# A change to a kernel

A Trainium2 kernel in raw Bass. Each change is traced through the code before it is run; then its result is given, and at the end why.

## The inputs

From the reference program:

~~~python
kernel_name = 'mk_dlrm_tower_d1_rec_r8_3ad142'
~~~

The reference program's inputs, by name, type and shape:

~~~text
dense_ctx: float32 [512, 16]
ids: int32 [512, 39]
tbl_0: float32 [12500, 16]
tbl_1: float32 [1250, 16]
tbl_2: float32 [1250, 16]
tbl_3: float32 [1250, 16]
tbl_4: float32 [12500, 16]
tbl_5: float32 [1000, 16]
tbl_6: float32 [12500, 16]
tbl_7: float32 [12500, 16]
tbl_8: float32 [1000, 16]
tbl_9: float32 [1000, 16]
tbl_10: float32 [125000, 16]
tbl_11: float32 [12500, 16]
tbl_12: float32 [1250, 16]
tbl_13: float32 [1250, 16]
tbl_14: float32 [1250, 16]
tbl_15: float32 [1000, 16]
tbl_16: float32 [1250, 16]
tbl_17: float32 [12500, 16]
tbl_18: float32 [12500, 16]
tbl_19: float32 [1000, 16]
tbl_20: float32 [1250, 16]
tbl_21: float32 [12500, 16]
tbl_22: float32 [1250, 16]
tbl_23: float32 [1000, 16]
tbl_24: float32 [12500, 16]
tbl_25: float32 [125000, 16]
tbl_26: float32 [125000, 16]
tbl_27: float32 [125000, 16]
tbl_28: float32 [1000, 16]
tbl_29: float32 [1250, 16]
tbl_30: float32 [1250, 16]
tbl_31: float32 [12500, 16]
tbl_32: float32 [1000, 16]
tbl_33: float32 [12500, 16]
tbl_34: float32 [1000, 16]
tbl_35: float32 [125000, 16]
tbl_36: float32 [1000, 16]
tbl_37: float32 [125000, 16]
tbl_38: float32 [12500, 16]
W_top1: float32 [272, 512]
b_top1: float32 [512]
W_top2: float32 [512, 256]
b_top2: float32 [256]
W_top3: float32 [256, 1]
L0_rec_W0: float32 [128, 1521, 1]
L0_rec_W1: float32 [128, 4992, 1]
~~~

## The kernel

This version passes the check below. Parts that the changes do not touch are left out, as marked.

~~~python
from contextlib import ExitStack
import numpy as np
import concourse.bass as bass
from concourse import mybir
F32 = mybir.dt.float32
BF16 = mybir.dt.bfloat16
I32 = mybir.dt.int32
U32 = mybir.dt.uint32
ALU = mybir.AluOpType
ACT = mybir.ActivationFunctionType
P = 128
BATCH = 512
FIELDS = 39
DIM = 16
HID = 128
DENSE = 16
TOP1 = 512
TOP2 = 256
BTILES = BATCH // P
BLOCKS = 3
ROWS = BLOCKS * FIELDS
PLAIN = (0, 3, 6, 9)
FANS = (9, 21)
TILES = ((0, 0, 3), (0, 1, 3), (0, 2, 3), (0, 3, 3), (1, 3, 3), (1, 2, 3), (1, 1, 2))
NT = len(TILES)
def covered_differences():
    out = []
    for fan, plain, blocks in TILES:
# ... lines 29 to 33 left out
CHUNKS = 4
PART = P // CHUNKS
COLS = PART * DIM
STEPS = BTILES * CHUNKS
TURNED = PLAIN[-1] + ROWS
assert FANS[-1] + BLOCKS - 1 + FIELDS <= TURNED <= P
GROUPS = 4
TILES_R = 4
SHARE = 2
RTILE = P // TILES_R
# ... lines 44 to 46 left out
PAIR_RING = 14
# ... lines 48 to 54 left out
LOOK_TILES = 2
LOOK = LOOK_TILES * P
# ... lines 57 to 59 left out
def image_at(f):
    return DIM * (8 * min(f, SMALL8) + DEEP * max(f - SMALL8, 0))
IMAGE = image_at(SMALL)
IMAGE8 = image_at(SMALL8)
SPREADS = tuple((f, min(f + 4, SMALL)) for f in range(0, SMALL, 4))
LOOKUPS = ((0, 4), (4, 8), (8, 10), (10, 13), (13, 16), (16, 19), (19, 21))
NS = len(SPREADS)
NL = len(LOOKUPS)
# ... lines 68 to 79 stand in the diff
    with ExitStack() as ctx:
        def sb(name, shape, dt=F32):
            return ctx.enter_context(nc.sbuf_tensor(name, shape, dt))
        def bank(name):
            return ctx.enter_context(nc.psum_tensor(name, [P, 512], F32))
        def sem(name):
            return ctx.enter_context(nc.semaphore(name))
        MADE = len(PLAIN) - 1 + len(FANS)
# ... lines 88 to 93 stand in the diff
        stacks = sb("stacks", [P, 2, MADE, COLS])
        pairs = sb("pairs", [P, PAIR_RING, COLS])
        w0_t = sb("w0_t", [P, NT, P])
        w1_t = sb("w1_t", [P, FIELDS, P])
        h1_rows = sb("h1_rows", [P, 2, GROUPS, P])
        own = sb("own", [P, SHARE])
        x_diag = sb("x_diag", [P, 2, CHUNKS * GROUPS, XF, SHARE])
# ... lines 101 to 109 left out
        high_i = sb("high_i", [P, LOOK_TILES, SMALL], I32)
        high_f = sb("high_f", [P, LOOK_TILES, SMALL])
        mask = sb("mask", [P, LOOK_TILES, SMALL, DEEP])
        image_sb = sb("image_sb", [P, IMAGE])
        chosen = sb("chosen", [P, 2, 512])
        w0_a = sb("w0_a", [ROWS, NT, P])
# ... lines 116 to 121 stand in the diff
        wt3_sb = sb("wt3_sb", [P, TOP2 // P])
        b1_sb = sb("b1_sb", [P, TOP1 // P])
        b2_sb = sb("b2_sb", [P, TOP2 // P])
# ... lines 125 to 130 stand in the diff
        T = bank("turn_bank")
        L = [bank("layer1_bank0"), bank("layer1_bank1")]
        G = [bank(f"gram_bank{i}") for i in range(TILES_R)]
# ... lines 134 to 146 stand in the diff
        counts_done = sem("counts_done")
        counts_kept = sem("counts_kept")
        low_done = sem("low_done")
# ... lines 150 to 154 left out
        onehot_done = sem("onehot_done")
        looked_up = sem("looked_up")
        chosen_done = sem("chosen_done")
        selected = sem("selected")
        w0_kept = sem("w0_kept")
# ... lines 160 to 162 left out
        x_turned_done = sem("x_turned_done")
        ident_doubled = sem("ident_doubled")
        fan_picked = sem("fan_picked")
# ... lines 166 to 171 stand in the diff
        xcols_turned = sem("xcols_turned")
        xdiag_kept = sem("xdiag_kept")
        rows_kept = sem("rows_kept")
        gram_done = sem("gram_done")
        gram_kept_act = sem("gram_kept_act")
        gram_kept_dve = sem("gram_kept_dve")
        z2_done = sem("z2_done")
        z2_kept = sem("z2_kept")
        top1_done = sem("top1_done")
        top1_kept = sem("top1_kept")
        top2_done = sem("top2_done")
        top2_kept = sem("top2_kept")
        y_done = sem("y_done")
# ... lines 185 to 199 stand in the diff
        def fan_stack(fan, s, rows):
# ... lines 201 to 214 stand in the diff
            return (G[1], G[2])[m][:, 0:P]
# ... lines 216 to 242 stand in the diff
                    sp.wait_ge(pair_formed, NT * (s - 1))
                def make_fan(fan):
                    for j in range(BLOCKS):
                        first = FANS[fan] + j
                        sp.dma_start(fan_stack(fan, s, slice(j * FIELDS, (j + 1) * FIELDS)),
                                     turned_cols(t, c, slice(first, first + FIELDS))
# ... lines 249 to 258 stand in the diff
                make_stacks(s)
            sp.wait_ge(y_kept, BTILES)
            sp.dma_start(out, y_sb[:]).then_inc(y_out, 16)
            sp.wait_ge(y_out, 16)
        @block.gpsimd
        def _(pool):
# ... lines 265 to 271 left out
            for t in range(BTILES):
                if t >= 2:
                    pool.wait_ge(x_turned_done, CHUNKS * (t - 1))
# ... lines 275 to 280 left out
        def _(act):
# ... lines 282 to 284 left out
            def repeat_fields(t):
                act.wait_ge(x_landed[t], 16 * gathered(t))
                if t < LOOK_TILES:
                    act.wait_ge(selected, NL * (t + 1))
                again = FIELDS * DIM
                nc.scalar.activation(x2[:, t % 2, 2 * again:3 * again], x2[:, t % 2, 0:again], ACT.Copy
                                     ).then_inc(x2_done, 1)
            def keep_first_quarter(r):
                act.wait_ge(x_turned_done, r + 1)
                to = x_turned[0:TURNED, 0, 0:COLS].rearrange("p (b d) -> p b d", d=DIM)
                nc.scalar.activation(to[:, :, 4 * r:4 * r + 4],
                                     FIRST[r][0:TURNED, :].rearrange("p (d b) -> p b d", b=P)[:, 0:PART, :],
                                     ACT.Copy).then_inc(x_first, 1)
            def keep_other_quarters(r):
                if r == 2:
                    act.wait_ge(x_first, CHUNKS)
                to = x_turned[0:TURNED, 0, COLS:CHUNKS * COLS].rearrange("p (b d) -> p b d", d=DIM)
# ... lines 302 to 313 stand in the diff
                if t == 0:
                    act.wait_ge(own_done, 1)
                if t >= 2:
                    act.wait_ge(gram_done, CHUNKS * (t - 1))
                g0 = half * 2 * GROUPS
# ... lines 319 to 325 stand in the diff
                if s == 0:
                    for g in range(GROUPS):
                        last = nc.scalar.activation(h1_rows[:, 0, g, :], SIDE[g][:, 0:P], ACT.Copy)
                    last.then_inc(rows_kept, 1)
# ... lines 330 to 332 left out
                nc.scalar.activation(h1_rows[:, s % 2, :, :], L[s % 2][:].rearrange("p (g q) -> p g q", q=HID),
                                     ACT.Copy).then_inc(rows_kept, 1)
            def keep_gram(s):
                t, c = divmod(s, CHUNKS)
                act.wait_ge(gram_done, s + 1)
                if t and c == 0:
                    act.wait_ge(top1_done, t)
                for i in range(0, TILES_R // 2):
                    nc.scalar.activation(gram_blocks[:, c, i, :, :],
                                         G[i][:, 0:BANK_COLS].rearrange("p (g n) -> p g n", n=SLAB),
                                         ACT.Copy).then_inc(gram_kept_act, 1)
            def keep_z2(t):
# ... lines 345 to 360 stand in the diff
                    nc.scalar.activation(hid2[:, m, :], top2_bank(t, m), ACT.Relu,
                                         bias=b2_sb[:, m:m + 1]).then_inc(top2_kept, 1)
# ... lines 363 to 373 stand in the diff
                    if c and g == 0:
                        keep_rows(s - 1)
                    if s == 1 and g in COLS0_AT:
                        keep_xdiag(0, COLS0_AT.index(g))
                    if c and g == gram_at(s):
                        keep_gram(s - 1)
                    if t and c == 0:
                        if g == 0:
                            keep_z2(t - 1)
                        if g == TOP1_AT:
# ... lines 384 to 399 stand in the diff
                        keep_xdiag(t + 1, 1)
            last = BTILES - 1
            keep_z2(last)
            keep_top1(last)
            keep_top2(last)
            keep_y(last)
        @block.vector
        def _(dve):
            dve.wait_ge(ident_done, 1)
            nc.vector.tensor_reduce(own[:], ident[:].rearrange("p (i b d) -> p b i d", b=SHARE, d=DIM),
                                    mybir.AxisListType.XY, ALU.add).then_inc(own_done, 1)
# ... lines 411 to 429 left out
            def mark_rows(t, i):
                f0, f1 = SPREADS[i]
                dve.wait_ge(spread_done, NS * t + i + 1)
                nc.vector.tensor_scalar(
                    onehot[:, f0:f1, t * P:(t + 1) * P],
                    spread_bank(t, i)[:, 0:(f1 - f0) * P].rearrange("p (f b) -> p f b", b=P),
                    row_f[:, 0:1], None, ALU.is_equal).then_inc(onehot_done, 1)
            def select(t, l):
                f0, f1 = LOOKUPS[l]
                n, k = f1 - f0, depth(f0)
                at = NL * t + l
                dve.wait_ge(looked_up, at + 1)
                dve.wait_ge(mask_done, t + 1)
                if at >= 2:
                    dve.wait_ge(selected, at - 1)
                to = chosen[:, at % 2, 0:n * DIM * k].rearrange("p (f d k) -> p f d k", d=DIM, k=k)
                nc.vector.tensor_tensor(
                    to, lookup_bank(t, l)[:, 0:n * DIM * k].rearrange("p (f d k) -> p f d k", d=DIM, k=k),
                    mask[:, t, f0:f1, 0:k].unsqueeze(2).broadcast_to([P, n, DIM, k]),
                    ALU.mult).then_inc(chosen_done, 1)
                dve.wait_ge(chosen_done, at + 1)
                nc.vector.tensor_reduce(
                    x2[:, t, (LARGE + f0) * DIM:(LARGE + f1) * DIM].rearrange("p (f d) -> p f d", d=DIM), to,
                    mybir.AxisListType.X, ALU.add).then_inc(selected, 1)
            def repeat_fields(t):
                dve.wait_ge(x_landed[t], 16 * gathered(t))
                if t < LOOK_TILES:
                    dve.wait_ge(selected, NL * (t + 1))
                again = FIELDS * DIM
                rest = TURNED * DIM - 3 * again
                nc.vector.tensor_copy(x2[:, t % 2, again:2 * again], x2[:, t % 2, 0:again]).then_inc(x2_done, 1)
                nc.vector.tensor_copy(x2[:, t % 2, 3 * again:3 * again + rest], x2[:, t % 2, 0:rest]
                                      ).then_inc(x2_done, 1)
            def keep_first_quarter(r):
                dve.wait_ge(x_turned_done, r + 1)
                to = x_turned[0:TURNED, 0, 0:COLS].rearrange("p (b d) -> p b d", d=DIM)
                nc.vector.tensor_copy(to[:, :, 4 * r:4 * r + 4],
                                      FIRST[r][0:TURNED, :].rearrange("p (d b) -> p b d", b=P)[:, 0:PART, :]
                                      ).then_inc(x_first, 1)
            def form_pairs(s, n):
# ... lines 470 to 492 stand in the diff
                if t and c == 0:
                    dve.wait_ge(top1_done, t)
                for i in range(TILES_R // 2, TILES_R):
# ... lines 496 to 511 stand in the diff
                    nc.vector.tensor_copy(x_diag[:, slot, :, FIELDS, b],
                                          own[:, b:b + 1].to_broadcast([P, CHUNKS * GROUPS])).then_inc(ones_done, 1)
            for i in range(2):
                nc.vector.tensor_copy(ident_twice[:, i * FIELDS:(i + 1) * FIELDS], ident[0:FIELDS, 0:FIELDS]
                                      ).then_inc(ident_doubled, 1)
            dve.wait_ge(ident_doubled, 2)
            for fan in range(len(FANS)):
                first = ident_twice[:, FANS[fan]:FANS[fan] + 1]
                window = bass.AP(tensor=first.tensor, offset=first.offset,
# ... lines 521 to 545 stand in the diff
                at = NS * t + i
                if at == 0:
                    pe.wait_ge(low_kept, 2)
                if at >= 2:
                    pe.wait_ge(onehot_done, at - 1)
                f0, f1 = SPREADS[i]
                for f in range(f0, f1):
                    last = nc.tensor.matmul(spread_bank(t, i)[:, (f - f0) * P:(f - f0 + 1) * P],
                                            ident16[:, f:f + 1].broadcast_to([SMALL, P]),
                                            low16[:, t * P:(t + 1) * P], start=True, stop=True)
                last.then_inc(spread_done, 1)
            def look_up(t, l):
                at = NL * t + l
# ... lines 559 to 565 stand in the diff
                for f in range(f0, f1):
                    last = nc.tensor.matmul(lookup_bank(t, l)[:, (f - f0) * each:(f - f0 + 1) * each],
                                            onehot[:, f, t * P:(t + 1) * P],
                                            image_sb[:, image_at(f):image_at(f) + each], start=True, stop=True)
                last.then_inc(looked_up, 1)
            def turn_x(t, r):
                if r == 0:
                    pe.wait_ge(x2_done, 3 * (t + 1))
                if t == 0:
# ... lines 575 to 601 stand in the diff
                    pe.wait_ge(pair_formed, n + 1)
                    for g in range(GROUPS):
# ... lines 604 to 612 stand in the diff
                        pe.wait_ge(pair_formed, pair_at(s, n) + 1)
                    last = nc.tensor.matmul(L[s % 2][:, g * P:(g + 1) * P],
                                            pairs[0:rows, pair_slot(s, n), g * P:(g + 1) * P], w0_t[0:rows, n, :],
                                            start=(n == 0), stop=(n == NT - 1))
# ... lines 617 to 632 stand in the diff
            def form_gram(s):
                t, c = divmod(s, CHUNKS)
                pe.wait_ge(rows_kept, s + 1)
                if c == 0:
# ... lines 637 to 642 stand in the diff
                for g in range(GROUPS):
                    for i in range(TILES_R):
                        rows = slice(i * RTILE, (i + 1) * RTILE)
                        last = nc.tensor.matmul(
# ... lines 647 to 696 stand in the diff
                for j in range(M2):
                    last = nc.tensor.matmul(y_bank(t), wt3_sb[:, j:j + 1], hid2[:, j, :],
                                            start=(j == 0), stop=(j == M2 - 1))
                last.then_inc(y_done, 1)
            for i in range(NS):
                spread(0, i)
            for l in range(NL):
# ... lines 704 to 719 stand in the diff
                        turn_xcols(0, COLS0_AT.index(g))
                    if c and g == gram_at(s):
                        form_gram(s - 1)
                    if t and c == 0:
                        if g == TOP1_AT:
# ... lines 725 to 746 stand in the diff
def kernel(**inputs):
    import concourse.bacc as _bacc
# ... lines 749 to 754 left out
    order = list(FIELD_ORDER)
    all_ids = np.asarray(inputs["ids"])[:, order]
    ids = dram("ids", all_ids.reshape(BTILES, P, FIELDS).transpose(1, 0, 2), I32)
# ... lines 758 to 767 left out
    dense = dram("dense", np.asarray(inputs["dense_ctx"]).T)
    w0 = np.asarray(inputs["L0_rec_W0"]).reshape(HID, FIELDS, FIELDS)[:, order][:, :, order]
    w0_parts = np.zeros((2, ROWS, NT, HID), np.float32)
    for n, (fan, plain, blocks) in enumerate(TILES):
# ... lines 772 to 779 left out
    w1 = dram("w1", np.asarray(inputs["L0_rec_W1"]).reshape(HID, FIELDS, HID)[:, order].transpose(2, 1, 0))
    wt1 = dram("wt1", inputs["W_top1"])
    b1 = dram("b1", np.asarray(inputs["b_top1"]).reshape(TOP1 // P, P).T)
# ... lines 783 to 789 left out
~~~

## The check

Each version is built for the chip and then run in the instruction-level simulator with its race detector on. The run must end, and the outputs must be finite and agree with the reference within bounds. A version can fail by a data race, a semaphore race, a deadlock, NaN or inf, wrong values, a read of memory that it has not written, or a refusal by the build. The simulator fills memory that was never written with NaN and refuses most reads of bytes that still belong to an earlier tile.

## Change 1, to the kernel above

~~~diff
--- before.py
+++ after.py
@@ -68,12 +68,13 @@
 def spreads_for(l):
     return next(i + 1 for i, (f0, f1) in enumerate(SPREADS) if f1 >= LOOKUPS[l][1])
 COLS0_AT = (1, 2)
-TURN_AT = (1, 2, 3)
 TOP1_AT = 1
-TOP2_AT = 2
-Y_AT = 3
-Z2_SPLIT = 10
+TOP2_AT = 3
 DVE_GRAM_AT = 3
+DVE_TOP1_AT = 5
+LOOK_EARLY = 2
+LOOK_LATE = {(0, 1): (2,), (0, 2): (3,), (1, 6): (4, 5, 6)}
+PLAIN_ACT = (1, 2, 3)
 def gram_at(s):
     return 3 if s == 1 else 1
 def build(nc, ids, ids_small, tables, image, dense, w0a, w0b, w1, wt1, b1, wt2, b2, wt3, out):
@@ -88,6 +89,7 @@
         idx = sb("idx", [P, BTILES, FIELDS], I32)
         x2 = sb("x2", [P, 2, TURNED * DIM])
         fan_pick = sb("fan_pick", [FIELDS, len(FANS), ROWS])
+        plain_pick = sb("plain_pick", [FIELDS, ROWS])
         ident_twice = sb("ident_twice", [FIELDS, 2 * FIELDS])
         ident = sb("ident", [P, P])
         x_turned = sb("x_turned", [P, 2, CHUNKS * COLS])
@@ -116,6 +118,8 @@
         w0_b = sb("w0_b", [ROWS, NT, P])
         z2_sb = sb("z2_sb", [P, P])
         dense_t = sb("dense_t", [DENSE, BATCH])
+        dense_part = sb("dense_part", [P, TOP1 // P, BATCH])
+        hid1_sum = sb("hid1_sum", [P, TOP1 // P, P])
         wt1_z = sb("wt1_z", [P, 2, TOP1])
         wt1_d = sb("wt1_d", [DENSE, TOP1])
         wt2_sb = sb("wt2_sb", [P, TOP1 // P, TOP2])
@@ -125,6 +129,7 @@
         hid1 = sb("hid1", [P, TOP1 // P, P])
         hid2 = sb("hid2", [P, TOP2 // P, P])
         y_sb = sb("y_sb", [1, BATCH])
+        pre_sum = stacks[:, 0, 0, :].rearrange("p (m b) -> p m b", b=P)
         onehot = lookup_space[:].rearrange("p (f b) -> p f b", b=LOOK)
         gram_blocks = lookup_space[:, 0:P * XF].rearrange("p (c g i n) -> p c i g n", c=CHUNKS, g=GROUPS, n=SLAB)
         gram = lookup_space[:, 0:P * XF].rearrange("p (k f b) -> p k f b", f=XF, b=SHARE)
@@ -134,13 +139,17 @@
         Z = bank("tower_bank")
         FIRST = (T, G[0], G[1], G[2])
         FAN_BANKS = (G[3], Z)
+        PLAIN_BANK = L[1]
         SIDE = (L[0], T, G[0], G[1])
+        ROUNDS = (T, L[0], Z, L[1])
+        DENSE_BANKS = (T, Z)
         ids_in = sem("ids_in")
         small_ids_in = sem("small_ids_in")
         image_in = sem("image_in")
         w0_in = sem("w0_in")
         w1_in = sem("w1_in")
         small_in = sem("small_in")
+        dense_in = sem("dense_in")
         x_landed = [sem(f"x_landed{t}") for t in range(BTILES)]
         ident_zero = sem("ident_zero")
         ident_done = sem("ident_done")
@@ -166,6 +175,13 @@
         fans_done = sem("fans_done")
         x_first = sem("x_first")
         x_kept = sem("x_kept")
+        x_kept_dve = sem("x_kept_dve")
+        plain_done = sem("plain_done")
+        dense_done = sem("dense_done")
+        dense_kept = sem("dense_kept")
+        top1_summed = sem("top1_summed")
+        pre_done = sem("pre_done")
+        pre_kept = sem("pre_kept")
         stack_in = [[sem(f"stack{i}_in{slot}") for i in range(MADE)] for slot in range(2)]
         pair_formed = sem("pair_formed")
         tile_used = sem("tile_used")
@@ -185,15 +201,23 @@
         y_kept = sem("y_kept")
         y_out = sem("y_out")
         IMAGE_LOADS = 2
-        SMALL_LOADS = 7
+        SMALL_LOADS = 4
+        DENSE_LOADS = 3
         def spread_bank(t, i):
             return L[(NS * t + i) % 2]
         def lookup_bank(t, l):
-            return G[(NL * t + l) % 4]
+            late = {2: G[2], 3: G[2], 4: G[3], 5: Z, 6: G[2]}
+            return late[l] if t and l >= LOOK_EARLY else G[(NL * t + l) % 4]
+        ROUNDS_ACT = (0, 2)
+        ROUNDS_DVE = (1, 3)
+        def kept_act(t):
+            return CHUNKS + len(ROUNDS_ACT) * t
         def gathered(t):
             return LARGE if t < LOOK_TILES else FIELDS
         def turned_cols(t, c, rows):
             return x_turned[rows, t % 2, c * COLS:(c + 1) * COLS]
+        def cols_bank(t, half):
+            return L[0] if t and half else T
         def plain_stack(plain, s, rows):
             t, c = divmod(s, CHUNKS)
             return stacks[rows, s % 2, plain - 1, :] if plain else turned_cols(t, c, rows)
@@ -201,14 +225,14 @@
             return stacks[rows, s % 2, len(PLAIN) - 1 + fan, :]
         def fan_loads(s):
             return BLOCKS * (s // 2 + (s % 2))
+        def plain_loads(plain, s):
+            return s // 2 + 1 - (1 if plain == 1 and s % 2 == 0 else 0)
         def pair_at(s, n):
             return NT * s + n
         def pair_slot(s, n):
             return pair_at(s, n) % PAIR_RING
-        def top1_bank(t, m):
-            if t < BTILES - 1:
-                return Z[:, m * P:(m + 1) * P]
-            return (T, L[0], L[1], G[0])[m][:, 0:P]
+        def top1_bank(t):
+            return Z if t < BTILES - 1 else T
         def top2_bank(t, m):
             if t < BTILES - 1:
                 return Z[:, m * P:(m + 1) * P]
@@ -216,27 +240,30 @@
         def y_bank(t):
             return (Z if t < BTILES - 1 else G[3])[0:1, 0:P]
         z2_bank = Z[:, 0:P]
+        pre_bank = L[0]
         M1 = TOP1 // P
         M2 = TOP2 // P
         block = ctx.enter_context(nc.Block())
         @block.sync
         def _(sp):
             sp.dma_start(idx[:], ids).then_inc(ids_in, 16)
+            sp.dma_start(dense_t[:], dense).then_inc(dense_in, 16)
+            sp.dma_start(wt1_d[:], wt1[2 * HID:2 * HID + DENSE, :]).then_inc(dense_in, 16)
+            sp.dma_start(b1_sb[:], b1).then_inc(dense_in, 16)
             sp.wait_ge(image_in, 16 * IMAGE_LOADS)
             sp.dma_start(w0_a[:], w0a).then_inc(w0_in, 16)
             sp.dma_start(w0_b[:], w0b).then_inc(w0_in, 16)
-            sp.dma_start(w1_t[:], w1).then_inc(w1_in, 16)
-            sp.dma_start(dense_t[:], dense).then_inc(small_in, 16)
-            sp.dma_start(wt1_z[:], wt1[0:2 * HID, :].rearrange("(k p) n -> p k n", p=P)).then_inc(small_in, 16)
-            sp.dma_start(wt1_d[:], wt1[2 * HID:2 * HID + DENSE, :]).then_inc(small_in, 16)
             sp.dma_start(wt2_sb[:], wt2.rearrange("(k p) n -> p k n", p=P)).then_inc(small_in, 16)
             sp.dma_start(wt3_sb[:], wt3).then_inc(small_in, 16)
-            sp.dma_start(b1_sb[:], b1).then_inc(small_in, 16)
             sp.dma_start(b2_sb[:], b2).then_inc(small_in, 16)
+            sp.dma_start(wt1_z[:], wt1[0:2 * HID, :].rearrange("(k p) n -> p k n", p=P)).then_inc(small_in, 16)
+            sp.dma_start(w1_t[:], w1).then_inc(w1_in, 16)
             def make_stacks(s):
                 t, c = divmod(s, CHUNKS)
                 if s:
-                    sp.wait_ge(x_kept, CHUNKS * (t + 1))
+                    sp.wait_ge(x_kept, kept_act(t))
+                    if t:
+                        sp.wait_ge(x_kept_dve, len(ROUNDS_DVE) * t)
                 else:
                     sp.wait_ge(x_first, CHUNKS)
                 if s >= 2:
@@ -249,10 +276,11 @@
                                      ).then_inc(stack_in[s % 2][len(PLAIN) - 1 + fan], 16)
                 if s:
                     make_fan(0)
-                for plain in range(1, len(PLAIN)):
-                    sp.dma_start(plain_stack(plain, s, slice(0, ROWS)),
-                                 turned_cols(t, c, slice(PLAIN[plain], PLAIN[plain] + ROWS))
-                                 ).then_inc(stack_in[s % 2][plain - 1], 16)
+                if s not in PLAIN_ACT:
+                    for plain in range(1 if s else 2, len(PLAIN)):
+                        sp.dma_start(plain_stack(plain, s, slice(0, ROWS)),
+                                     turned_cols(t, c, slice(PLAIN[plain], PLAIN[plain] + ROWS))
+                                     ).then_inc(stack_in[s % 2][plain - 1], 16)
                 if s:
                     make_fan(1)
             for s in range(STEPS):
@@ -302,12 +330,27 @@
                 nc.scalar.activation(to[:, :, 4 * r:4 * r + 4],
                                      FIRST[r][0:TURNED, :].rearrange("p (d b) -> p b d", b=P)[:, PART:P, :],
                                      ACT.Copy).then_inc(x_kept, 1)
+            def make_plains(s):
+                if s == 1:
+                    act.wait_ge(x_kept, CHUNKS)
+                else:
+                    act.wait_ge(pair_formed, NT * (s - 1))
+                for plain in range(1, len(PLAIN)):
+                    act.dma_start(plain_stack(plain, s, slice(0, ROWS)),
+                                  turned_cols(0, s, slice(PLAIN[plain], PLAIN[plain] + ROWS))
+                                  ).then_inc(stack_in[s % 2][plain - 1], 16)
+            def keep_dense(m):
+                if m == 0:
+                    act.wait_ge(dense_in, 16 * DENSE_LOADS)
+                act.wait_ge(dense_done, m + 1)
+                nc.scalar.activation(dense_part[:, m, :], DENSE_BANKS[m % 2][:], ACT.Identity,
+                                     bias=b1_sb[:, m:m + 1]).then_inc(dense_kept, 1)
             def keep_turned(t, r):
                 act.wait_ge(x_turned_done, CHUNKS * t + r + 1)
                 if t >= 2 and r == 0:
                     act.wait_ge(pair_formed, NT * CHUNKS * (t - 1))
                 to = x_turned[0:TURNED, t % 2, :].rearrange("p (b d) -> p b d", d=DIM)
-                nc.scalar.activation(to[:, :, 4 * r:4 * r + 4], T[0:TURNED, :].rearrange("p (d b) -> p b d", b=P),
+                nc.scalar.activation(to[:, :, 4 * r:4 * r + 4], ROUNDS[r][0:TURNED, :].rearrange("p (d b) -> p b d", b=P),
                                      ACT.Copy).then_inc(x_kept, 1)
             def keep_xdiag(t, half):
                 act.wait_ge(xcols_turned, 2 * t + half + 1)
@@ -319,7 +362,7 @@
                 for b in range(SHARE):
                     nc.scalar.activation(
                         x_diag[:, t % 2, g0:g0 + 2 * GROUPS, 0:FIELDS, b],
-                        T[:, 0:2 * GROUPS * FIELDS].rearrange("p (g f) -> p g f", f=FIELDS),
+                        cols_bank(t, half)[:, 0:2 * GROUPS * FIELDS].rearrange("p (g f) -> p g f", f=FIELDS),
                         ACT.Copy, scale=own[:, b:b + 1]).then_inc(xdiag_kept, 1)
             def keep_rows(s):
                 act.wait_ge(tile_used, NT * (s + 1))
@@ -345,16 +388,16 @@
                 act.wait_ge(z2_done, t + 1)
                 nc.scalar.activation(z2_sb[:], z2_bank, ACT.Copy).then_inc(z2_kept, 1)
             def keep_top1(t):
+                for half in range(2):
+                    act.wait_ge(top1_summed, 2 * t + half + 1)
+                    if t and half == 0:
+                        act.wait_ge(top2_done, t)
+                    nc.scalar.activation(hid1[:, 2 * half:2 * half + 2, :], hid1_sum[:, 2 * half:2 * half + 2, :],
+                                         ACT.Relu).then_inc(top1_kept, 1)
+            def keep_top2(t):
+                act.wait_ge(top2_done, t + 1)
                 if t == 0:
                     act.wait_ge(small_in, 16 * SMALL_LOADS)
-                act.wait_ge(top1_done, t + 1)
-                if t:
-                    act.wait_ge(top2_done, t)
-                for m in range(M1):
-                    nc.scalar.activation(hid1[:, m, :], top1_bank(t, m), ACT.Relu,
-                                         bias=b1_sb[:, m:m + 1]).then_inc(top1_kept, 1)
-            def keep_top2(t):
-                act.wait_ge(top2_done, t + 1)
                 if t:
                     act.wait_ge(y_done, t)
                 for m in range(M2):
@@ -363,11 +406,15 @@
             def keep_y(t):
                 act.wait_ge(y_done, t + 1)
                 nc.scalar.activation(y_sb[0:1, t * P:(t + 1) * P], y_bank(t), ACT.Copy).then_inc(y_kept, 1)
+            for m in range(M1):
+                keep_dense(m)
             repeat_fields(0)
             keep_first_quarter(0)
             keep_first_quarter(1)
             for r in range(CHUNKS):
                 keep_other_quarters(r)
+            make_plains(1)
+            make_plains(2)
             for s in range(STEPS):
                 t, c = divmod(s, CHUNKS)
                 for g in range(GROUPS):
@@ -384,16 +431,17 @@
                             keep_top1(t - 1)
                         if g == TOP2_AT:
                             keep_top2(t - 1)
-                        if g == Y_AT:
-                            keep_y(t - 1)
-                    if c == CHUNKS - 1 and t + 1 < BTILES and g in TURN_AT:
-                        if g == TURN_AT[0]:
-                            repeat_fields(t + 1)
-                        keep_turned(t + 1, TURN_AT.index(g))
+                    if t and c == 1 and g == 0:
+                        keep_y(t - 1)
+                    if s == 1 and g == 1:
+                        make_plains(3)
                 if c == CHUNKS - 1:
+                    if t + 1 < BTILES:
+                        repeat_fields(t + 1)
                     keep_rows(s)
                     if t + 1 < BTILES:
-                        keep_turned(t + 1, CHUNKS - 1)
+                        for r in ROUNDS_ACT:
+                            keep_turned(t + 1, r)
                     keep_gram(s)
                     if t + 1 < BTILES:
                         keep_xdiag(t + 1, 0)
@@ -470,23 +518,28 @@
                 fan, plain, blocks = TILES[n]
                 rows = blocks * FIELDS
                 t, c = divmod(s, CHUNKS)
+                one = plain_stack(plain, s, slice(0, rows))
                 if s:
                     dve.wait_ge(stack_in[s % 2][len(PLAIN) - 1 + fan], 16 * fan_loads(s))
                     other = fan_stack(fan, s, slice(0, rows))
                 else:
                     dve.wait_ge(fans_done, fan + 1)
                     other = FAN_BANKS[fan][0:rows, :]
-                if plain:
-                    dve.wait_ge(stack_in[s % 2][plain - 1], 16 * (s // 2 + 1))
+                if s == 0 and plain == 1:
+                    dve.wait_ge(plain_done, 1)
+                    one = PLAIN_BANK[0:rows, :]
+                elif plain:
+                    dve.wait_ge(stack_in[s % 2][plain - 1], 16 * plain_loads(plain, s))
                 elif s:
-                    dve.wait_ge(x_kept, CHUNKS * (t + 1))
+                    dve.wait_ge(x_kept, kept_act(t))
+                    if t:
+                        dve.wait_ge(x_kept_dve, len(ROUNDS_DVE) * t)
                 else:
                     dve.wait_ge(x_first, CHUNKS)
                 at = pair_at(s, n)
                 if at >= PAIR_RING:
                     dve.wait_ge(tile_used, at - PAIR_RING + 1)
-                nc.vector.tensor_tensor(pairs[0:rows, pair_slot(s, n), :], plain_stack(plain, s, slice(0, rows)),
-                                        other, ALU.mult).then_inc(pair_formed, 1)
+                nc.vector.tensor_tensor(pairs[0:rows, pair_slot(s, n), :], one, other, ALU.mult).then_inc(pair_formed, 1)
             def keep_gram(s):
                 t, c = divmod(s, CHUNKS)
                 dve.wait_ge(gram_done, s + 1)
@@ -496,16 +549,33 @@
                     nc.vector.tensor_copy(gram_blocks[:, c, i, :, :],
                                           G[i][:, 0:BANK_COLS].rearrange("p (g n) -> p g n", n=SLAB)
                                           ).then_inc(gram_kept_dve, 1)
+            def keep_turned(t, r):
+                dve.wait_ge(x_turned_done, CHUNKS * t + r + 1)
+                to = x_turned[0:TURNED, t % 2, :].rearrange("p (b d) -> p b d", d=DIM)
+                nc.vector.tensor_copy(to[:, :, 4 * r:4 * r + 4],
+                                      ROUNDS[r][0:TURNED, :].rearrange("p (d b) -> p b d", b=P)
+                                      ).then_inc(x_kept_dve, 1)
+            def sum_top1(t):
+                if t == 0:
+                    dve.wait_ge(dense_kept, M1)
+                dve.wait_ge(top1_done, t + 1)
+                if t:
+                    dve.wait_ge(top1_kept, 2 * t)
+                for half in range(2):
+                    m = slice(2 * half, 2 * half + 2)
+                    other = dense_part[:, m, t * P:(t + 1) * P]
+                    if t == BTILES - 1:
+                        dve.wait_ge(pre_kept, 1)
+                        other = pre_sum[:, m, :]
+                    nc.vector.tensor_tensor(hid1_sum[:, m, :],
+                                            top1_bank(t)[:].rearrange("p (m b) -> p m b", b=P)[:, m, :], other,
+                                            ALU.add).then_inc(top1_summed, 1)
+            def sum_pre():
+                dve.wait_ge(pre_done, 1)
+                nc.vector.tensor_tensor(pre_sum, pre_bank[:].rearrange("p (m b) -> p m b", b=P),
+                                        dense_part[:, :, (BTILES - 1) * P:BTILES * P], ALU.add).then_inc(pre_kept, 1)
             for i in range(NS):
                 mark_rows(0, i)
-            for l in range(NL):
-                select(0, l)
-            for i in range(NS):
-                mark_rows(1, i)
-            dve.wait_ge(w0_in, 32)
-            nc.vector.tensor_tensor(w0_t[0:ROWS, :, :], w0_a[:], w0_b[:], ALU.add).then_inc(w0_kept, 1)
-            for l in range(NL):
-                select(1, l)
             dve.wait_ge(own_done, 1)
             for slot in range(2):
                 for b in range(SHARE):
@@ -521,25 +591,48 @@
                                  ap=[list(first.ap[0]), [1, BLOCKS], [1, FIELDS]])
                 nc.vector.tensor_copy(fan_pick[:, fan, :].rearrange("p (j f) -> p j f", f=FIELDS), window
                                       ).then_inc(fan_picked, 1)
+            first = ident_twice[:, PLAIN[1]:PLAIN[1] + 1]
+            window = bass.AP(tensor=first.tensor, offset=first.offset,
+                             ap=[list(first.ap[0]), [0, BLOCKS], [1, FIELDS]])
+            nc.vector.tensor_copy(plain_pick[:].rearrange("p (j f) -> p j f", f=FIELDS), window
+                                  ).then_inc(fan_picked, 1)
+            for l in range(NL):
+                select(0, l)
+            for i in range(NS):
+                mark_rows(1, i)
+            dve.wait_ge(w0_in, 32)
+            nc.vector.tensor_tensor(w0_t[0:ROWS, :, :], w0_a[:], w0_b[:], ALU.add).then_inc(w0_kept, 1)
+            for l in range(LOOK_EARLY):
+                select(1, l)
             repeat_fields(0)
             keep_first_quarter(2)
             keep_first_quarter(3)
-            for n in range(NT):
-                form_pairs(0, n)
+            def form_chunk(s):
+                t, c = divmod(s - 1, CHUNKS)
+                for n in range(NT):
+                    if s >= 3 and c < CHUNKS - 1 and c and n == DVE_GRAM_AT:
+                        keep_gram(s - 2)
+                    if t and c == 0 and n == DVE_TOP1_AT:
+                        sum_top1(t - 1)
+                    if s < STEPS:
+                        form_pairs(s, n)
+                    for l in LOOK_LATE.get((s, n), ()):
+                        select(1, l)
+            form_chunk(0)
             for s in range(STEPS):
                 t, c = divmod(s, CHUNKS)
                 if c == CHUNKS - 1:
                     keep_gram(s - 1)
+                    if t + 1 < BTILES:
+                        repeat_fields(t + 1)
+                        for r in ROUNDS_DVE:
+                            keep_turned(t + 1, r)
                     keep_gram(s)
-                for n in range(NT):
-                    if 0 < c < CHUNKS - 1 and s > 1 and n == DVE_GRAM_AT:
-                        keep_gram(s - 1)
-                    if s + 1 < STEPS:
-                        form_pairs(s + 1, n)
+                form_chunk(s + 1)
                 if s == 1:
                     keep_gram(0)
-                if c == CHUNKS - 2 and t + 1 < BTILES:
-                    repeat_fields(t + 1)
+            sum_pre()
+            sum_top1(BTILES - 1)
         @block.tensor
         def _(pe):
             def spread(t, i):
@@ -559,7 +652,15 @@
                 pe.wait_ge(onehot_done, NS * t + spreads_for(l))
                 if at == 0:
                     pe.wait_ge(image_in, 16 * IMAGE_LOADS)
-                if at >= 4:
+                if t and l == 2:
+                    pe.wait_ge(x_kept, CHUNKS - 1)
+                elif t and l in (3, 6):
+                    pe.wait_ge(selected, NL + (3 if l == 3 else 4))
+                elif t and l == 4:
+                    pe.wait_ge(pair_formed, 4)
+                elif t and l == 5:
+                    pe.wait_ge(pair_formed, NT)
+                elif at >= 4:
                     pe.wait_ge(selected, at - 3)
                 f0, f1 = LOOKUPS[l]
                 each = DIM * depth(f0)
@@ -575,27 +676,44 @@
                     to = FIRST[r]
                     if r == 0:
                         pe.wait_ge(ident_done, 1)
-                        pe.wait_ge(selected, NL * LOOK_TILES)
+                        pe.wait_ge(selected, NL + LOOK_EARLY)
+                        pe.wait_ge(dense_kept, M1)
                 else:
-                    to = T
-                    if r:
-                        pe.wait_ge(x_kept, CHUNKS * t + r)
-                    else:
+                    to = ROUNDS[r]
+                    if r == 0:
                         pe.wait_ge(xdiag_kept, 2 * SHARE * t)
+                    elif r == 1:
+                        pe.wait_ge(rows_kept, CHUNKS * t - 1)
+                    elif r == 2 and t >= 2:
+                        pe.wait_ge(y_kept, t - 1)
+                    elif r == 3:
+                        pe.wait_ge(rows_kept, CHUNKS * t)
                 for j in range(4):
                     rows = x2[:, t % 2, :].rearrange("p (f d) -> p d f", d=DIM)[:, 4 * r + j, :]
                     last = nc.tensor.transpose(to[0:TURNED, j * P:(j + 1) * P], rows, ident[:])
                 last.then_inc(x_turned_done, 1)
             def pick_fan(fan):
                 if fan == 0:
-                    pe.wait_ge(fan_picked, len(FANS))
+                    pe.wait_ge(fan_picked, len(FANS) + 1)
                     pe.wait_ge(x_first, CHUNKS)
                 last = nc.tensor.matmul(FAN_BANKS[fan][0:ROWS, :], fan_pick[:, fan, :],
                                         turned_cols(0, 0, slice(0, FIELDS)), start=True, stop=True)
                 last.then_inc(fans_done, 1)
+            def pick_plain():
+                pe.wait_ge(onehot_done, NS * LOOK_TILES)
+                last = nc.tensor.matmul(PLAIN_BANK[0:ROWS, :], plain_pick[:], turned_cols(0, 0, slice(0, FIELDS)),
+                                        start=True, stop=True)
+                last.then_inc(plain_done, 1)
+            def dense_layer(m):
+                if m == 0:
+                    pe.wait_ge(dense_in, 16 * DENSE_LOADS)
+                if m >= 2:
+                    pe.wait_ge(dense_kept, m - 1)
+                last = nc.tensor.matmul(DENSE_BANKS[m % 2][:], wt1_d[:, m * P:(m + 1) * P], dense_t[:],
+                                        start=True, stop=True)
+                last.then_inc(dense_done, 1)
             def first_step():
                 pe.wait_ge(w0_kept, 1)
-                pe.wait_ge(onehot_done, NS * LOOK_TILES)
                 pe.wait_ge(x_kept, CHUNKS - 1)
                 for n in range(NT):
                     rows = TILES[n][2] * FIELDS
@@ -604,9 +722,14 @@
                         last = nc.tensor.matmul(SIDE[g][:, 0:P], pairs[0:rows, n, g * P:(g + 1) * P],
                                                 w0_t[0:rows, n, :], start=(n == 0), stop=(n == NT - 1))
                     last.then_inc(tile_used, 1)
+                    if n == 1:
+                        look_up(1, 3)
             def layer1(s, g):
+                t, c = divmod(s, CHUNKS)
                 if g == 0 and s >= 2:
                     pe.wait_ge(rows_kept, s - 1)
+                if t and c == 0 and g == 0:
+                    pe.wait_ge(xdiag_kept, 2 * SHARE * (t + 1))
                 for n in range(NT):
                     rows = TILES[n][2] * FIELDS
                     if g == 0:
@@ -617,16 +740,18 @@
                     if g == GROUPS - 1:
                         last.then_inc(tile_used, 1)
             def turn_xcols(t, half):
-                if half:
-                    pe.wait_ge(xdiag_kept, SHARE * (2 * t + 1))
-                elif t == 0:
-                    pe.wait_ge(x_kept, CHUNKS)
-                    pe.wait_ge(rows_kept, 1)
-                else:
-                    pe.wait_ge(x_kept, CHUNKS * (t + 1))
+                if t == 0:
+                    if half:
+                        pe.wait_ge(xdiag_kept, SHARE)
+                    else:
+                        pe.wait_ge(x_kept, CHUNKS)
+                        pe.wait_ge(rows_kept, 1)
+                elif half == 0:
+                    pe.wait_ge(x_kept, kept_act(t))
+                    pe.wait_ge(x_kept_dve, len(ROUNDS_DVE) * t)
                 for k in range(2 * GROUPS):
                     c, g = divmod(half * 2 * GROUPS + k, GROUPS)
-                    last = nc.tensor.transpose(T[:, k * FIELDS:(k + 1) * FIELDS],
+                    last = nc.tensor.transpose(cols_bank(t, half)[:, k * FIELDS:(k + 1) * FIELDS],
                                                turned_cols(t, c, slice(0, FIELDS))[:, g * P:(g + 1) * P],
                                                ident[0:FIELDS, 0:FIELDS])
                 last.then_inc(xcols_turned, 1)
@@ -637,6 +762,7 @@
                     pe.wait_ge(xdiag_kept, 2 * SHARE * (t + 1))
                 if s == 0:
                     pe.wait_ge(ones_done, 2 * SHARE)
+                    pe.wait_ge(selected, NL * LOOK_TILES)
                 else:
                     pe.wait_ge(gram_kept_act, TILES_R // 2 * s)
                     pe.wait_ge(gram_kept_dve, TILES_R // 2 * s)
@@ -647,50 +773,51 @@
                             G[i][:, g * SHARE * XF:(g + 1) * SHARE * XF], h1_rows[rows, s % 2, g, :],
                             x_diag[rows, t % 2, c * GROUPS + g, :, :], start=True, stop=True)
                 last.then_inc(gram_done, 1)
-            def second_layer(t, f0, f1):
-                if f0 == 0:
-                    if t == 0:
-                        pe.wait_ge(w1_in, 16)
-                    else:
-                        pe.wait_ge(y_kept, t)
-                    pe.wait_ge(gram_kept_act, TILES_R // 2 * CHUNKS * (t + 1))
-                    pe.wait_ge(gram_kept_dve, TILES_R // 2 * CHUNKS * (t + 1))
-                for f in range(f0, f1):
+            def second_layer(t):
+                if t == 0:
+                    pe.wait_ge(w1_in, 16)
+                else:
+                    pe.wait_ge(y_kept, t)
+                if t + 1 < BTILES:
+                    pe.wait_ge(x_kept, kept_act(t + 1))
+                pe.wait_ge(gram_kept_act, TILES_R // 2 * CHUNKS * (t + 1))
+                pe.wait_ge(gram_kept_dve, TILES_R // 2 * CHUNKS * (t + 1))
+                for f in range(FIELDS):
                     last = nc.tensor.matmul(z2_bank, w1_t[:, f, :], gram[:, :, f, :],
                                             start=(f == 0), stop=(f == FIELDS - 1))
-                if f1 == FIELDS:
-                    last.then_inc(z2_done, 1)
+                last.then_inc(z2_done, 1)
+            def top1_z1(bank, last):
+                for m in range(M1):
+                    done = nc.tensor.matmul(bank[:, m * P:(m + 1) * P], wt1_z[:, 0, m * P:(m + 1) * P],
+                                            gram[:, :, FIELDS, :], start=True, stop=True)
+                done.then_inc(last, 1)
             def top1(t):
                 if t == 0:
                     pe.wait_ge(small_in, 16 * SMALL_LOADS)
-                if t < BTILES - 1:
-                    pe.wait_ge(z2_kept, t + 1)
-                    for m in range(M1):
-                        cols = slice(m * P, (m + 1) * P)
-                        nc.tensor.matmul(top1_bank(t, m), wt1_d[:, cols], dense_t[:, t * P:(t + 1) * P],
+                pe.wait_ge(z2_kept, t + 1)
+                bank = top1_bank(t)
+                for m in range(M1):
+                    cols = slice(m * P, (m + 1) * P)
+                    if t < BTILES - 1:
+                        nc.tensor.matmul(bank[:, cols], wt1_z[:, 0, cols], gram[:, :, FIELDS, :],
                                          start=True, stop=False)
-                        nc.tensor.matmul(top1_bank(t, m), wt1_z[:, 0, cols], gram[:, :, FIELDS, :],
-                                         start=False, stop=False)
-                        last = nc.tensor.matmul(top1_bank(t, m), wt1_z[:, 1, cols], z2_sb[:],
-                                                start=False, stop=True)
-                else:
-                    for m in range(M1):
-                        cols = slice(m * P, (m + 1) * P)
-                        nc.tensor.matmul(top1_bank(t, m), wt1_d[:, cols], dense_t[:, t * P:(t + 1) * P],
-                                         start=True, stop=False)
-                        nc.tensor.matmul(top1_bank(t, m), wt1_z[:, 0, cols], gram[:, :, FIELDS, :],
-                                         start=False, stop=False)
-                    pe.wait_ge(z2_kept, t + 1)
-                    for m in range(M1):
-                        last = nc.tensor.matmul(top1_bank(t, m), wt1_z[:, 1, m * P:(m + 1) * P], z2_sb[:],
-                                                start=False, stop=True)
+                    last = nc.tensor.matmul(bank[:, cols], wt1_z[:, 1, cols], z2_sb[:],
+                                            start=(t == BTILES - 1), stop=True)
                 last.then_inc(top1_done, 1)
             def top2(t):
-                pe.wait_ge(top1_kept, M1 * (t + 1))
-                for m in range(M2):
+                if t < BTILES - 1:
+                    pe.wait_ge(top1_kept, 2 * (t + 1))
+                    for m in range(M2):
+                        for j in range(M1):
+                            last = nc.tensor.matmul(top2_bank(t, m), wt2_sb[:, j, m * P:(m + 1) * P], hid1[:, j, :],
+                                                    start=(j == 0), stop=(j == M1 - 1))
+                else:
                     for j in range(M1):
-                        last = nc.tensor.matmul(top2_bank(t, m), wt2_sb[:, j, m * P:(m + 1) * P], hid1[:, j, :],
-                                                start=(j == 0), stop=(j == M1 - 1))
+                        if j % 2 == 0:
+                            pe.wait_ge(top1_kept, 2 * t + j // 2 + 1)
+                        for m in range(M2):
+                            last = nc.tensor.matmul(top2_bank(t, m), wt2_sb[:, j, m * P:(m + 1) * P], hid1[:, j, :],
+                                                    start=(j == 0), stop=(j == M1 - 1))
                 last.then_inc(top2_done, 1)
             def top3(t):
                 pe.wait_ge(top2_kept, M2 * (t + 1))
@@ -704,16 +831,22 @@
                 look_up(0, l)
             for i in range(NS):
                 spread(1, i)
-            for l in range(NL):
+                if i < M1:
+                    dense_layer(i)
+            for l in range(LOOK_EARLY):
                 look_up(1, l)
             for r in range(CHUNKS):
                 turn_x(0, r)
             pick_fan(0)
+            pick_plain()
             pick_fan(1)
             for s in range(STEPS):
                 t, c = divmod(s, CHUNKS)
                 if s == 0:
+                    look_up(1, 2)
                     first_step()
+                    for l in (4, 5, 6):
+                        look_up(1, l)
                     continue
                 for g in range(GROUPS):
                     if s == 1 and g in COLS0_AT:
@@ -725,22 +858,23 @@
                             top1(t - 1)
                         if g == TOP2_AT:
                             top2(t - 1)
-                        if g == Y_AT:
-                            top3(t - 1)
-                    if c == CHUNKS - 1 and t + 1 < BTILES and g in TURN_AT:
-                        turn_x(t + 1, TURN_AT.index(g))
+                    if t and c == 1 and g == 0:
+                        top3(t - 1)
                     layer1(s, g)
                 if c == CHUNKS - 1:
                     if t + 1 < BTILES:
-                        turn_x(t + 1, CHUNKS - 1)
+                        for r in range(CHUNKS):
+                            turn_x(t + 1, r)
                     form_gram(s)
                     if t + 1 < BTILES:
                         turn_xcols(t + 1, 0)
-                        second_layer(t, 0, Z2_SPLIT)
                         turn_xcols(t + 1, 1)
-                        second_layer(t, Z2_SPLIT, FIELDS)
+                        second_layer(t)
             last_tile = BTILES - 1
-            second_layer(last_tile, 0, FIELDS)
+            pe.wait_ge(gram_kept_act, TILES_R // 2 * STEPS)
+            pe.wait_ge(gram_kept_dve, TILES_R // 2 * STEPS)
+            top1_z1(pre_bank, pre_done)
+            second_layer(last_tile)
             top1(last_tile)
             top2(last_tile)
             top3(last_tile)
~~~

### Trace

1. Hunks in order.
- Constants: `TURN_AT`, `Y_AT` and `Z2_SPLIT` go; `TOP2_AT`=3, `DVE_TOP1_AT`, `LOOK_EARLY`=2, `LOOK_LATE` and `PLAIN_ACT` come.
- SBUF: `plain_pick`, `dense_part`, `hid1_sum`; `pre_sum` aliases `stacks[:,0,0,:]`.
- Banks: `PLAIN_BANK`=L[1], `ROUNDS`=(T,L0,Z,L1), `DENSE_BANKS`=(T,Z), `pre_bank`=L[0], new `top1_bank`, `cols_bank` and `lookup_bank`.
- Semaphores: `dense_in`, `x_kept_dve`, `plain_done`, `dense_done`, `dense_kept`, `top1_summed`, `pre_done`, `pre_kept`.
- SP: load order changes, and some plain stacks move to ACT (s=1,2,3) or to PE (plain 1, s=0).
- ACT: `make_plains`, `keep_dense`, turned rounds 0 and 2, relu from `hid1_sum`.
- DVE: turned rounds 1 and 3, `sum_top1`, `sum_pre`, late selects, a PSUM `one` in `form_pairs`.
- PE: `dense_layer`, `pick_plain`, late lookups, unsplit `second_layer`, `top1_z1`.

2. Growth in bytes per partition: `dense_part` 4*512*4=8192, `hid1_sum` 2048, `plain_pick` 117*4=468. The full total cannot be formed because declarations are left out.

3. Dense layer. SP makes three `dense_in` increments of 16, and PE and ACT both wait 48. m=0 uses T, m=1 Z, m=2 T after `dense_kept`>=1, m=3 Z after >=2. `turn_x(0,0)` waits `dense_kept`>=4 before T is overwritten. The calls `if i < M1: dense_layer(i)` cover m=0..3, since NS=6. Closed.

4. `plain_pick`: the window starts at column 3 of `ident_twice`, block step 0, 39 columns, so row 39j+f picks field (3+f) mod 39. That equals turned row 3+39j+f. `fan_picked` gets 2+1=3 increments and PE waits 3. `PLAIN_BANK`=L[1] is free after `onehot_done`>=12. Closed on contents.

5. Late lookups. With NL=7, (1,0) is at 7 in G[3] and (1,1) is at 8 in G[0]. `turn_x(0,0)` waits `selected`>=9, which frees both. The first rounds then fill `FIRST = (T, G[0], G[1], G[2])`, so round 3 is in G[2]. Next, at s=0, PE runs `look_up(1, 2)`, whose bank is `late[2]`=G[2]. Who still reads G[2]?
- DVE `keep_first_quarter(3)` reads it and increments `x_first`; `pick_fan(0)` waits `x_first`>=4. Ordered.
- ACT `keep_other_quarters(3)` reads `FIRST[r][0:TURNED, :]` columns PART:P of each group from G[2] and then increments `x_kept` for the fourth time.

6. The wait for that lookup is `if t and l == 2: pe.wait_ge(x_kept, CHUNKS - 1)`, that is 3. The ACT loop `for r in range(CHUNKS): keep_other_quarters(r)` brings `x_kept` to 3 once r=0,1,2 have finished (T, G[0], G[1]). The read for r=3 has not signalled. Does another wait cover it? PE waits passed after the first rounds' transposes and before the lookup are `x_first`>=4, `fan_picked`>=3 and `onehot_done`>=12. The two DVE counts say nothing about ACT's fourth copy. In `x_first`, ACT's contributions are its quarters 0 and 1, before the other quarters. The lookup's own `onehot_done` adds nothing. `x_kept`>=4 is first waited in `turn_xcols(0,0)` at s=1. So PE writes G[2] while ACT reads it, unordered. The same count in `first_step` is enough there, because `SIDE` uses L0, T, G0 and G1 but not G2.

7. The overlap is not merely formal. ACT starts r=3 directly after r=2, and the third increment releases PE for matmuls into that bank. The Trainium skill's PSUM page says that a TensorE write and a ScalarE read of one bank and quadrant at once is a collision, with wrong data for the reader.

8. Remaining late lookups. (1,3) in G[2] waits `selected`>=10, after select(1,2). (1,4) in G[3] waits `pair_formed`>=4, the fan 0 tiles. (1,5) in Z waits 7, the fan 1 tiles. (1,6) in G[2] waits `selected`>=11. On DVE, select(1,2) follows pair 1 and select(1,3) follows pair 2, while PE issues lookup (1,3) after consuming pair 1, so there is no cycle. `form_gram(0)` waits `selected`>=14, reached after pair (1,6), and that pair needs no `tile_used` (at=13<14). Closed.

9. `form_pairs(0,n)` with plain 1 has `one = PLAIN_BANK[0:rows, :]` and `other = FAN_BANKS[fan][0:rows, :]`. TILES n=1 is (0,1,3) and n=6 is (1,1,2), so each is a VectorE `tensor_tensor` with two PSUM inputs. The Trainium skill's PSUM page says that at most one tensor input may come from PSUM, and the chip reads the second as zeros with no error. This is a second fault: wrong products on the chip, or a refusal if a builder check exists. The page names no such refusal. These pairs come after the lookup's release path begins.

10. Stacks. ACT `make_plains(1)` waits `x_kept`>=4; s=2 waits `pair_formed`>=7; s=3 waits 14. `form_chunk(0)` does not need ACT past its quarters, so ACT blocking on 7 is not circular. `plain_loads(1,2)`=1 because s=0 has no load of plain 1; `plain_loads(2,2)`=2. SP loads plains 2 and 3 at s=0. Counts agree.

11. Rounds, t=1: T waits `xdiag_kept`>=4; L0 waits `rows_kept`>=3; Z was freed by `selected`>=14; L1 waits `rows_kept`>=4. Middle, t=2: Z waits `y_kept`>=1, and `top3(0)` runs at s=5. `kept_act(3)`=10 and `x_kept_dve`>=6 match two increments per tile on each engine. `turn_xcols(t,1)` in L0 follows both counts, and `layer1(4t,0)` waits `xdiag_kept` 4(t+1). Closed.

12. Tail. `top1_z1` writes L0 after `rows_kept`=16 in `form_gram(15)`. `pre_sum` overwrites slot 0 after DVE's s=14 pairs. `sum_top1(3)` waits `pre_kept`. Last `top2` puts m=0 and m=1 in different banks, so interleaved starts do not clear each other. Closed.

13. Forecast: two faults stand. The G[2] write after `x_kept`>=3 lacks any order against ACT's fourth read on every schedule, and the race detector meets it at the first step. The two-PSUM product is met later as values, unless a build check catches it first. The data race is the likelier first report, with a build refusal as the alternative.

Verdict before the run: it fails with a data race (chance of passing: 4 in 100).

### Result

The version was refused by the build.

~~~text
AssertionError: tensor_tensor: in0 and in1 cannot both be in PSUM; an instruction reads at most one non-scalar input from PSUM (copy one to SBUF first)
  line 454, in build: @block.vector
  line 621, in _: form_chunk(0)
  line 618, in form_chunk: form_pairs(s, n)
  line 542, in form_pairs: nc.vector.tensor_tensor(pairs[0:rows, pair_slot(s, n), :], one, other, ALU.mult).then_inc(pair_formed, 1)
~~~

## Trying a fix

Step 9 found this fault: the message names the `tensor_tensor` of `form_pairs(0, n)`, with `one` in `PLAIN_BANK` and `other` in `FAN_BANKS`. One operand must be in SBUF; `stacks[:, 0, 0, :]` is idle at s=0. The count of steps 5 and 6 needs `CHUNKS` too.

~~~diff
--- before.py
+++ after.py
@@ -178,4 +178,5 @@
         x_kept_dve = sem("x_kept_dve")
         plain_done = sem("plain_done")
+        plain_kept = sem("plain_kept")
         dense_done = sem("dense_done")
         dense_kept = sem("dense_kept")
@@ -527,6 +528,8 @@
                     other = FAN_BANKS[fan][0:rows, :]
                 if s == 0 and plain == 1:
-                    dve.wait_ge(plain_done, 1)
-                    one = PLAIN_BANK[0:rows, :]
+                    if n == 1:
+                        dve.wait_ge(plain_done, 1)
+                        nc.vector.tensor_copy(one, PLAIN_BANK[0:rows, :]).then_inc(plain_kept, 1)
+                    dve.wait_ge(plain_kept, 1)
                 elif plain:
                     dve.wait_ge(stack_in[s % 2][plain - 1], 16 * plain_loads(plain, s))
@@ -654,5 +657,5 @@
                     pe.wait_ge(image_in, 16 * IMAGE_LOADS)
                 if t and l == 2:
-                    pe.wait_ge(x_kept, CHUNKS - 1)
+                    pe.wait_ge(x_kept, CHUNKS)
                 elif t and l in (3, 6):
                     pe.wait_ge(selected, NL + (3 if l == 3 else 4))
~~~

The copy covers all 117 rows at n=1, and `plain_kept` orders it before both products, which then read one PSUM input each. `make_plains(2)` waits `pair_formed`>=7 before it overwrites the slot, and `layer1(1, 0)` waits 8 before it writes L[1]. Waiting for the fourth `x_kept` adds no cycle, since ACT's fourth copy needs nothing later from PE. No SBUF is added. The remaining risk is a fault in the many new waits that the build refusal hid. Chance of passing: 79 in 100.

The patched version passed the check.

The pass confirms that the copy into `stacks`, ordered by `plain_kept`, makes both products buildable, which cures the fault; the patched version was not run on a chip. DVE now makes one extra copy before pair 1, so the products' direct read of `PLAIN_BANK` is given up, while the pick on PE stays. The `x_kept` hunk mends the wait of step 6, but no run tested it alone.

## Why change 1 failed

The rule is the PSUM page's: a VectorE instruction takes at most one tensor input from PSUM, and the builder asserts it. Before the change, `form_pairs` always read its first operand through `plain_stack`, an SBUF view, so `other` could lie in a PSUM bank at s=0.

On a chip. The build refuses this version, so no program exists and nothing reaches a chip.

The trace in hindsight. Step 9 found the exact pair, n = 1 and n = 6, with both operands in PSUM. Step 13 then ranked it second, as "met later as values, unless a build check catches it first". The check builds each version before simulating it, and its list of failures includes a refusal by the build. An operand pair that the PSUM page forbids should therefore have been weighed as a likely refusal, ahead of any race: no step runs before the build ends. The ranking in step 13 and the verdict of a data race are therefore wrong about what the check reports first.

Steps 5 to 7 hold on the code: `pe.wait_ge(x_kept, CHUNKS - 1)` leaves ACT's fourth read of `G[2]` unordered against `look_up(1, 2)`. That race was not run. The patched version lacks it, since the wait is `CHUNKS`.

To carry over. When a change moves a tensor input of a VectorE instruction from an SBUF view into a PSUM bank, check where any other tensor input lives for each loop case. Rank a forbidden operand pair before races, since the build comes before the simulator.
